# A change to a kernel

A Trainium2 kernel in raw Bass. Each change is traced through the code before it is run; then its result is given, and at the end why.

## The inputs

From the reference program:

~~~python
kernel_name = 'mk_macaron_d2_jaxref_r8_cc1d8a'
~~~

The reference program's inputs, by name, type and shape:

~~~text
L0_attn_in_features: float32 [8, 512, 128]
L0_attn_W_q: float32 [128, 128]
L0_attn_W_k: float32 [128, 128]
L0_attn_W_v: float32 [128, 128]
L0_attn_W_o: float32 [128, 128]
L0_ffn_router_w: float32 [128, 8]
L0_ffn_router_b: float32 [8]
L0_ffn_W1: float32 [8, 128, 512]
L0_ffn_b1: float32 [8, 512]
L0_ffn_W2: float32 [8, 512, 128]
L0_ffn_b2: float32 [8, 128]
L1_attn_rms_mix_w: float32 [128]
L1_attn_rms_ffn_w: float32 [128]
L1_attn_Wg: float32 [128, 128]
L1_attn_bg: float32 [128]
L1_attn_Wv: float32 [128, 128]
L1_attn_bv: float32 [128]
L1_attn_Wd: float32 [128, 128]
L1_attn_bd: float32 [128]
L1_attn_W_gate: float32 [384, 128]
L1_attn_W_up: float32 [384, 128]
L1_attn_W_out: float32 [128, 384]
L1_ffn_weight: float32 [128, 128]
L1_ffn_bias: float32 [128]
~~~

## The kernel

This version passes the check below. Parts that the changes do not touch are left out, as marked.

~~~python
from contextlib import ExitStack
import numpy as np
import concourse.bass as bass
from concourse import mybir
F32 = mybir.dt.float32
F32R = mybir.dt.float32r
BF16 = mybir.dt.bfloat16
U32 = mybir.dt.uint32
ALU = mybir.AluOpType
ACT = mybir.ActivationFunctionType
AX = mybir.AxisListType
NB = 8
S = 512
D = 128
NE = 8
NC = 4
NH = 16
NF = 3
HH = 4
NG = NH // HH
SB = 256
ORDER = [(1, (0, 1)), (1, (2, 3, 4)), (1, (5, 6, 7)), (2, (0, 1, 2)), (2, (3, 4, 5)), (2, (6, 7))]
PHASES = len(ORDER)
USES = [(m, b) for m, batches in ORDER for b in batches]
UNIT = {x: q for q, x in enumerate(USES)}
class Phase:
    def __init__(self, f):
        self.units = len(ORDER[f][1])
        self.tiles, self.blocks = self.units * S // 128, (2 * self.units * S + NE * (SB - 1)) // SB
        self.unit, self.tile, self.block = 0, 0, 0
        if f:
            p = PHASE[f - 1]
            self.unit, self.tile, self.block = p.unit + p.units, p.tile + p.tiles, p.block + p.blocks
PHASE = []
for _f in range(PHASES):
    PHASE.append(Phase(_f))
OF_UNIT = [f for f in range(PHASES) for _ in range(PHASE[f].units)]
OF_TILE = [f for f in range(PHASES) for _ in range(PHASE[f].tiles)]
OF_BLOCK = [f for f in range(PHASES) for _ in range(PHASE[f].blocks)]
NBLK, NTILE = len(OF_BLOCK), len(OF_TILE)
TILES, KB = max(p.tiles for p in PHASE), max(p.blocks for p in PHASE)
SLOTS = KB * SB
ZR = 5
TAIL_LANE = (0, 1, 0, 2, 3, 1, 0, 2)
TAILS = max(TAIL_LANE) + 1
def lane_before(b):
    return max([p for p in range(b) if TAIL_LANE[p] == TAIL_LANE[b]], default=-1)
WROW = 2048 + 2
WR = 4
PR = 10
SG = 4
YR = 5
QR = 3
NEG = -1.0e38
MAGIC = 1.5 * 2.0 ** 23
SCALE = 8.0 ** -0.5
POOL_BANKS = (0, 1, 3, 4, 6, 7)
STAGES = {
    "sload": ("S0.1+7", [], 1),
    "split": ("G1.4 A1 D1.2 S0.1+8", [], 1),
    "wquant": ("D0.85 A0.2 D1.4 D1.3 P0.34 A0.25", [(4, 5)], 1),
    "prep": ("D1.3 G1.1 D0.15 A1.6 P0.57 A0.5 P0.8 D1.4 A0.2 D1.2", [(4, 5), (6, 7)], 2),
    "route": ("P0.23 D4.8", [(0, 1)], 1),
    "scat": ("G2.1+3", [], 1),
# ... lines 65 to 88 left out
SLACK = 0.1
def last_tile(f):
    return PHASE[f].tile + PHASE[f].tiles - 1
def last_block(f):
    return PHASE[f].block + PHASE[f].blocks - 1
# ... lines 94 to 135 left out
        ring = [("val", (u - PR // 2) // 5, (0, 0, 1, 1, 2)[(u - PR // 2) % 5])]
# ... lines 137 to 169 left out
    before, after = {}, {}
    for (stage, _, _), queue in queues.items():
# ... lines 172 to 207 left out
        stage, _, engine = key
# ... lines 209 to 223 left out
class Flow:
    def __init__(self, sems, steps, lane_of=None):
        self.sems, self.steps, self.count = sems, {s: i for i, s in enumerate(steps.split())}, [0] * len(sems)
        self.lane_of = lane_of
    def place(self, u, name):
        if self.lane_of:
            lane = self.lane_of[u]
            return lane, self.lane_of[:u].count(lane) * len(self.steps) + self.steps[name]
        lane = u % len(self.sems)
        return lane, u // len(self.sems) * len(self.steps) + self.steps[name]
    def step(self, u, name):
        lane, n = self.place(u, name)
        assert self.count[lane] == n, (name, u, self.count, n)
        self.count[lane] += 1
        return self.sems[lane], 1
    def at(self, u, name):
        lane, n = self.place(u, name)
        return self.sems[lane], n + 1
class Waits:
    def __init__(self, e):
        self.e, self.seen = e, {}
    def wait_ge(self, sem, n):
        if self.seen.get(id(sem), 0) < n:
            self.e.wait_ge(sem, n)
            self.seen[id(sem)] = n
def build(nc, a, out):
    ctx = ExitStack()
    with ctx:
        def sb(name, shape, dt=F32):
            return ctx.enter_context(nc.sbuf_tensor(name, shape, dt))
        def sem(name):
            return ctx.enter_context(nc.semaphore(name))
        def flow(name, steps, lanes=1, lane_of=None):
            return Flow([sem(f"{name}_{i}") for i in range(lanes)], steps, lane_of)
        def tail_flow(name, steps):
            return flow(name, steps, TAILS, TAIL_LANE)
        bank = [ctx.enter_context(nc.psum_tensor(f"bank{i}", [128, 512], F32)) for i in range(8)]
# ... lines 261 to 267 left out
        hlo = [sb(f"hlo{i}", [128, 2, SB], F32R) for i in range(4)]
        yb = [sb(f"yb{i}", [128, SB]) for i in range(2)]
        yt = [sb(f"yt{i}", [128, SB // 128, 128]) for i in range(2)]
        yg = [sb(f"yg{i}", [128, 2, 128]) for i in range(YR)]
        Qs = [sb(f"Qs{i}", [128, HH // 2, S], F32R) for i in range(QR)]
        Ks = [sb(f"Ks{i}", [128, HH // 2, S], F32R) for i in range(QR)]
        P = sb("P", [128, PR, S])
# ... lines 275 to 282 left out
        wqk = sb("wqk", [D, 4, D])
        wv = sb("wv", [D, D])
        wo = sb("wo", [D, D])
        rot = sb("rot", [D, 2, S])
        wg3 = sb("wg3", [D, 3, D])
        wga, wup = sb("wga", [D, 384]), sb("wup", [D, 384])
        wout = sb("wout", [128, NF, D])
        wdT = sb("wdT", [D, D])
        ident = sb("ident", [128, 128])
        identb = sb("identb", [128, 128], BF16)
        mask = sb("mask", [128, 128], BF16)
        tri, ones = sb("tri", [128, 128], BF16), sb("ones", [128, 128], BF16)
        small = sb("small", [128, 504])
        iota = small[:, 32:40]
        b3, mixw, ffnw = small[:, 40:43], small[:, 43:44], small[:, 44:45]
        slots, kth, part = small[:, 45:49], small[:, 0:KB], small[:, 64:65]
        go_on, bt = small[:, 65:65 + 8 * TILES], small[:, 193:193 + 2 * NE].rearrange("p (e c) -> p e c", e=NE)
        biasb = small[:, 233:361]
        hb3, mhalf, hbias = small[:, 361:364], small[:, 364:368], small[:, 368:496]
        one8 = small[:, 496:504]
        rwt, rwr, rw0 = sb("rwt", [D, NE]), sb("rwr", [D, NE]), sb("rw0", [D, NE])
        o1, o2, cb = sb("o1", [128, TILES, 8]), sb("o2", [128, TILES, 8]), sb("cb", [128, TILES, 8], BF16)
        gate = sb("gate", [128, NB, 2, 4])
        rt = sb("rt", [128, 5, 8 * TILES])
        rs = sb("rs", [128, 24 + KB + 2 * TILES + 32])
        rk = sb("rk", [128, KB, 8])
        pos = sb("pos", [128, 2, 2, TILES], U32)
        ei = sb("ei", [128, 2, KB], U32)
        sm_a, sm_m = sb("sm_a", [128, 44]), sb("sm_m", [128, 104])
        sm_p, sm_f = [sb(f"sm_p{i}", [128, 144]) for i in range(2)], [sb(f"sm_f{i}", [128, 112]) for i in range(TAILS)]
        ix = [sb(f"ix{i}", [128, 4, 8], U32) for i in range(2)]
        qd = nc.dram_tensor("q_scratch", [2, NH, 32, S], F32, kind="Internal").ap()
        kd = nc.dram_tensor("k_scratch", [2, NH, 32, S], F32, kind="Internal").ap()
        wd = nc.dram_tensor("w_scratch", [NE * 128, WROW], F32, kind="Internal").ap()
        zd = [nc.dram_tensor(f"z_scratch{i}", [SLOTS, D], F32, kind="Internal").ap() for i in range(2)]
        yd = [nc.dram_tensor(f"y_scratch{i}", [SLOTS, D], F32, kind="Internal").ap() for i in range(2)]
        l_first, l_const, l_att, l_late, l_zero = (sem(n) for n in ("l_first", "l_const", "l_att", "l_late", "l_zero"))
        l_x = [sem(f"l_x{b}") for b in range(NB)]
        l_raw = [sem(f"l_raw{n}") for n in range(SG)]
# ... lines 322 to 325 left out
        s_y = [sem("s_y0"), sem("s_y1")]
        l_yg = [sem(f"l_yg{n}") for n in range(YR)]
        s_qk = [sem("s_qk0"), sem("s_qk1")]
        l_stack = [sem(f"l_stack{n}") for n in range(QR)]
# ... lines 330 to 363 left out
        def flat(ap):
            return ap.rearrange("p j c -> p (j c)")
        def blocks(ap):
            return ap.rearrange("p (j c) -> p j c", c=128)
        def shared(stage, u, k, i=0):
            return bank[bank_of[stage, u, k][i]][:, :]
        def follow(engine, stages):
            live = {}
            for _, stage, u, k, by in rows:
                if by == engine:
                    if (stage, u) not in live:
                        live[stage, u] = stages[stage](u)
                    next(live[stage, u])
            assert all(next(part, None) is None for part in live.values())
        def stat_views(sm_):
            st = sm_[:, 0:24].rearrange("p (j c) -> p j c", c=6)
            mv = sm_[:, 24:32].rearrange("p (j c) -> p j c", c=2)
            return st, mv, sm_[:, 32:36], sm_[:, 36:40], sm_[:, 40:44]
        M = sm_m[:, 40:56].rearrange("p (j h) -> p j h", j=4)
# ... lines 383 to 385 left out
        def x_ready(w, q):
            m, b = USES[q]
            if m == 1:
                w.wait_ge(l_x[b], 16)
            else:
                w.wait_ge(*d_head.at(b, "x"))
        def slots_written(w, f):
            w.wait_ge(s_slot[f % 2], 32 * sum(PHASE[g].tiles for g in range(f % 2, f + 1, 2)))
        def pieces(e_):
            return e_[:, 0:2048].rearrange("p (a h c) -> p a h c", a=2, h=2)
        def last_row(n):
            return flat((tb[1][2], tb[1][3], tb[1][4], tb[0][4])[n % SG])
        def sync_program(e):
            w = Waits(e)
            def begin():
                e.dma_start(xs[:, 0, :, :], a["x"][0]).then_inc(l_x[0], 16)
                e.dma_start(ident[:, :], a["ident"]).then_inc(l_first, 16)
                e.dma_start(small[:, 0:361], a["small"]).then_inc(l_first, 16)
                e.dma_start(rw0[:, :], a["rwt"]).then_inc(l_first, 16)
                e.dma_start(rwr[:, :], a["rwr"]).then_inc(l_first, 16)
                e.dma_start(xs[:, 1, :, :], a["x"][1]).then_inc(l_x[1], 16)
                e.dma_start(flat(tb[1][0])[:, 0:128], a["tri"]).then_inc(l_const, 16)
                e.dma_start(flat(tb[1][1])[:, 0:128], a["mask"]).then_inc(l_const, 16)
                e.dma_start(flat(tb[0][1])[:, 0:128], a["wt"]).then_inc(l_const, 16)
                w.wait_ge(*p_init.at(0, "zero"))
                for f in range(2):
                    for i in range(0, SLOTS, 1024):
                        n = min(1024, SLOTS - i)
                        e.dma_start(zd[f][i:i + n].rearrange("(p j) d -> p j d", p=128), zeros[:, 0:n // 128, :]).then_inc(l_zero, 16)
                w.wait_ge(l_first, 64)
                e.dma_start(wd[:, 2048:WROW].rearrange("(e p) c -> p e c", p=128), bt).then_inc(s_bias, 16)
            def later():
                for b in range(2, NB):
                    e.dma_start(xs[:, b, :, :], a["x"][b]).then_inc(l_x[b], 16)
                e.dma_start(wqk[:, :, :], a["wqk"]).then_inc(l_att, 16)
                e.dma_start(wv[:, :], a["wv"]).then_inc(l_att, 16)
                e.dma_start(rot[:, :, :], a["rot"]).then_inc(l_att, 16)
                e.dma_start(wo[:, :], a["wo"]).then_inc(l_att, 16)
                e.dma_start(wg3[:, :, :], a["wg3"]).then_inc(l_late, 16)
                e.dma_start(wga[:, :], a["wga"]).then_inc(l_late, 16)
                e.dma_start(wup[:, :], a["wup"]).then_inc(l_late, 16)
                e.dma_start(wout[:, :, :], a["wout"]).then_inc(l_late, 16)
            def sload(n):
                if n >= SG:
                    w.wait_ge(*d_split.at(n - SG, "lo"))
                e.dma_start(P[:, 2 * (n % SG):2 * (n % SG) + 2, :], a["w12"][n]).then_inc(l_raw[n % SG], 16)
                e.dma_start(last_row(n), a["wr"][n]).then_inc(l_raw[n % SG], 16)
                if n == 3:
                    later()
                yield
            def split(n):
                w.wait_ge(*d_split.at(n, "lo"))
                e.dma_start(wd[128 * n:128 * n + 128, 0:2048], wt[n % WR][:, 0:2048].bitcast(F32)).then_inc(s_w[n % WR], 16)
                yield
            def zin(u):
                f = OF_BLOCK[u]
                k = u - PHASE[f].block
                w.wait_ge(l_zero, 160)
                slots_written(w, f)
                if u >= 2:
                    w.wait_ge(*t_zin.at(u - 2, "z"))
                e.dma_start(zin_b[u % 2][:, :, :], zd[f % 2][SB * k:SB * k + SB].rearrange("(p j) d -> p j d", p=128)
                            ).then_inc(l_zin[u % 2], 16)
                yield
            def yout(u):
                f = OF_BLOCK[u]
                k = u - PHASE[f].block
                w.wait_ge(*a_yout.at(u, "t"))
                e.dma_start(yd[f % 2][SB * k:SB * k + SB].rearrange("(p j) d -> p j d", p=128), yt[u % 2][:, :, :]
                            ).then_inc(s_y[u % 2], 16)
                yield
            def wload(u):
# ... lines 458 to 460 left out
                if u == 0:
                    w.wait_ge(s_bias, 16)
                    for n in range(WR):
                        w.wait_ge(s_w[n], 16 * (NE // WR))
                if u >= WR:
                    w.wait_ge(*t_res.at(2 * (u - WR) + 1, "y"))
                    w.wait_ge(*a_yout.at(u - WR, "y"))
                row = e.value_load(ei[0:1, f % 2, k:k + 1], min_val=0, max_val=128 * (NE - 1))
                e.dma_start(wt[u % WR][:, :].bitcast(F32), wd[bass.DynSlice(row, 128), :]).then_inc(l_wt[u % WR], 16)
                yield
            def proj(b):
                par = b % 2
                for i, dst in enumerate((qd, kd)):
                    if b >= 2:
                        for n in range(NG * (b - 2), NG * (b - 1)):
                            w.wait_ge(l_stack[n % QR], 64 * (n // QR + 1))
                    w.wait_ge(*a_proj.at(b, ("qh", "kh")[i]))
                    w.wait_ge(*d_proj.at(b, ("ql", "kl")[i]))
                    for r in range(4):
                        low = (r // 2, r % 2)[i]
                        e.dma_start(dst[par, :, 8 * r:8 * r + 8, :], (ab[3], ab[0])[low][:, :]).then_inc(s_qk[par], 16)
                    yield
# ... lines 483 to 495 left out
            def mrow(n):
                q_ = Qs[n % QR]
                w.wait_ge(*a_row.at(n, "m"))
                w.wait_ge(l_stack[n % QR], 64 * (n // QR + 1))
                for h in range(HH):
                    p0 = 64 * (h % 2) + 32
                    e.dma_start(q_[p0:p0 + 2, h // 2, :].bitcast(F32), mr[2 * h:2 * h + 2, :].bitcast(F32)).then_inc(l_row[n % 2], 16)
                yield
            def mxb(b):
                w.wait_ge(*d_mx[1].at(b, "x"))
                e.dma_start(out[b], xs[:, b, :, :]).then_inc(s_out, 16)
                yield
# ... lines 508 to 512 left out
        def tensor_program(e):
            w = Waits(e)
            freed = {}
            def mm(o, lhs, rhs, start, stop, **kw):
                return e.matmul(o, lhs, rhs, start=start, stop=stop, **kw)
            def take(stage, u, k, *readers):
                for bk, reader in zip(bank_of[stage, u, k], readers, strict=True):
                    if bk in freed:
                        w.wait_ge(*freed[bk])
                    freed[bk] = reader
                return bank[bk][:, :]
            def turn(o, src):
                for j in range(src.shape[1]):
                    t = e.transpose(o[:, j * 128:(j + 1) * 128], src[:, j, :], ident[:, :])
                return t
            def prep(q):
                z, lane = zb[:, q % ZR, :, :], q % 2
                w.wait_ge(l_first, 64)
                w.wait_ge(*a_prep.at(q, "z"))
                w.wait_ge(*p_init.at(0, "zero"))
# ... lines 533 to 541 left out
            def route(f):
                o = take("route", f, 0, d_route.at(f, "p"))
                T = PHASE[f].tiles
                for q in range(PHASE[f].unit, PHASE[f].unit + PHASE[f].units):
                    w.wait_ge(*d_prep.at(q, "c"))
                w.wait_ge(*d_init.at(0, "tri"))
                c = cb[:, 0:T, :].rearrange("p j e -> p (j e)")
                mm(o[:, 0:8 * T], tri[:, :], c, True, False, skip_group_check=True)
                mm(o[:, 8 * T:16 * T], ones[:, :], c, False, True, skip_group_check=True).then_inc(*t_route.step(f, "n"))
                yield
            def zin(u):
                o = take("zin", u, 1, d_zin.at(u, "lo"))
                w.wait_ge(l_zin[u % 2], 16 * (u // 2 + 1))
                turn(o, zin_b[u % 2][:, :, :]).then_inc(*t_zin.step(u, "z"))
                yield
# ... lines 557 to 585 left out
            def yout(u):
                o = take("yout", u, 1, a_yout.at(u, "t"))
                w.wait_ge(*a_yout.at(u, "y"))
                turn(o, yb[u % 2][:, :].rearrange("p (j c) -> p j c", c=128)).then_inc(*t_yout.step(u, "t"))
                yield
# ... lines 591 to 607 left out
            def pair(lhs, h, n, cols):
                return lhs[n % QR][64 * (h % 2):64 * (h % 2) + 34, h // 2, cols]
# ... lines 610 to 614 left out
                def scores(a_, qb, col, start):
                    for s_ in range(2):
                        o, h, width, at = shared("maxi", i, 0, s_), 2 * a_ + s_, 128 * (qb + 1), (64 * s_, 0)
                        lhs, rhs = pair(Qs, h, n, slice(qb * 128, (qb + 1) * 128))[0:32], pair(Ks, h, n, slice(0, width))[0:32]
                        if qb:
                            mm(o[:, col:col + width], lhs, rhs, start, False, skip_group_check=True, tile_position=at)
                        else:
                            mm(o[:, col - 128:col + 128].rearrange("p (a c) -> p a c", a=2), lhs,
                               rhs.unsqueeze(1).to_broadcast([32, 2, 128]), start, False, skip_group_check=True, tile_position=at)
                def diags(*cols):
                    for s_ in range(2):
                        for col in cols:
                            t = mm(shared("maxi", i, 0, s_)[:, col:col + 128], identb[:, :], mask[:, :], False, True,
                                   skip_group_check=True)
                    return t
# ... lines 630 to 643 left out
            def mrow(n):
                o = take("mrow", n, 1, a_row.at(n, "m"))
                w.wait_ge(*d_row.at(n, "lo"))
                for j in range(4):
                    t = e.transpose(o[0:2 * HH, j * 128:(j + 1) * 128], M2[:, j, :, :].rearrange("p h c -> p (h c)"), ident[:, :])
                t.then_inc(*t_row.step(n, "t"))
                yield
# ... lines 651 to 654 left out
                def scores(a_, j, col, start):
                    for s_ in range(2):
                        o, h, at = shared("scor", i, 0, s_), 2 * a_ + s_, (64 * s_, 0)
                        lhs, rhs = pair(Ks, h, n, slice(j * 128, (j + 1) * 128)), pair(Qs, h, n, slice(j * 128, S))
                        if j < 3:
                            t = mm(o[:, col:col + S - 128 * j], lhs, rhs, start, True, skip_group_check=True, tile_position=at)
                        else:
                            t = mm(o[:, col - 128:col + 128].rearrange("p (a c) -> p a c", a=2), lhs,
                                   rhs.unsqueeze(1).to_broadcast([34, 2, 128]), start, True, skip_group_check=True,
                                   tile_position=at)
                    return t
# ... lines 666 to 678 left out
                def pv(i, j, k, col):
                    w.wait_ge(*p_sc.at((10 * n + k) // 2, f"m{k % 2}"))
                    return mm(v_bank[32 * i:32 * i + 16, j * 128:S], va[:, j, 4 * g + i, :],
                              P[:, (10 * n + k) % PR, col:col + S - 128 * j], j == 0, j == 2, skip_group_check=True)
# ... lines 683 to 705 left out
            def heads(b):
                o = take("heads", b, 0, a_head.at(b, "h"))
                w.wait_ge(*d_val.at(NG * b + 3, "h"))
                turn(o, hd[:, :, :]).then_inc(*t_head.step(b, "h"))
                yield
                o = take("heads", b, 2, d_head.at(b, "x"))
                w.wait_ge(*a_head.at(b, "h"))
                for j in range(4):
                    t = mm(o[:, j * 128:(j + 1) * 128], ob[:, j * 128:(j + 1) * 128], wo[:, :], j == 0, j == 3,
                           skip_group_check=True)
                t.then_inc(*t_head.step(b, "o"))
                yield
            def wquant(_):
                o = take("wquant", 0, 4, a_wq.at(0, "w"))
                w.wait_ge(*d_wq.at(0, "o"))
                e.transpose(o[:, 0:128], tb[0][0][:, 0, :], ident[:, :]).then_inc(*t_wq.step(0, "w"))
                yield
# ... lines 723 to 737 left out
            def gated(b):
                T = lane_t[TAIL_LANE[b]]
# ... lines 740 to 778 left out
        def vector_program(e):
            w = Waits(e)
            def begin():
                w.wait_ge(l_first, 64)
                e.memset(mhalf, -0.5)
                e.memset(one8, 1.0)
                e.memset(rt[:, 0, :], 0.0)
                e.tensor_scalar(hb3, b3, 0.5, None, ALU.mult)
                e.tensor_scalar(hbias, biasb, 0.5, None, ALU.mult)
                e.tensor_copy(identb[:, :], ident[:, :]).then_inc(*d_init.step(0, "identb"))
                e.tensor_tensor(rwt[:, :], rw0[:, :], rwr[:, :], ALU.subtract).then_inc(*d_init.step(0, "rw"))
                e.memset(ones[:, :], 1.0).then_inc(*d_init.step(0, "half"))
            def later():
                w.wait_ge(l_const, 48)
                e.tensor_copy(mask[:, :], tb[1][1][:, 0, :]).then_inc(*d_init.step(0, "mask"))
                e.tensor_copy(tri[:, :], tb[1][0][:, 0, :]).then_inc(*d_init.step(0, "tri"))
                e.memset(v_bank[:, :], 0.0).then_inc(*d_init.step(0, "bank"))
                for i in range(QR):
                    e.memset(Ks[i][32:34, :, :].bitcast(F32), 1.0)
                    t = e.memset(Ks[i][96:98, :, :].bitcast(F32), 1.0)
                t.then_inc(*d_init.step(0, "keys"))
            def stats(src, sm_, f, u, names):
                st, mv, ve, _, _ = stat_views(sm_)
                for j in range(4):
                    t = e.bn_stats(st[:, j, :], src[:, j, :])
                t.then_inc(*f.step(u, names[0]))
                w.wait_ge(*f.at(u, names[0]))
                for j in range(4):
                    t = e.bn_aggr(mv[:, j, :], st[:, j, :])
                t.then_inc(*f.step(u, names[1]))
            def shift(sm_, f, u):
                _, mv, ve, _, _ = stat_views(sm_)
                w.wait_ge(*f.at(u, "agg"))
                e.tensor_scalar(ve, mv[:, :, 1], 1e-5, None, ALU.add).then_inc(*f.step(u, "eps"))
            def minus(sm_, f, p, u):
                _, mv, _, rs_, nm = stat_views(sm_)
                w.wait_ge(*p.at(u, "rs"))
                e.scalar_tensor_tensor(out=nm, in0=mv[:, :, 0], scalar=-1.0, in1=rs_, op0=ALU.mult, op1=ALU.mult
                                       ).then_inc(*f.step(u, "nm"))
            def split(n):
                hi, lo = (pieces(wt[n % WR])[:, :, h, :] for h in range(2))
                w.wait_ge(*a_split.at(n, "hi"))
                e.tensor_tensor(lo, P[:, 2 * (n % SG):2 * (n % SG) + 2, :], hi.bitcast(F32), ALU.subtract
                                ).then_inc(*d_split.step(n, "lo"))
                yield
            def prep(q):
# ... lines 825 to 854 left out
                w.wait_ge(*a_prep.at(q, "e"))
                e.tensor_scalar(dd, ee, 1.0, None, ALU.add).then_inc(*f.step(q, "den"))
                w.wait_ge(*f.at(q, "den"))
                e.reciprocal(g1, dd).then_inc(*f.step(q, "rec"))
                w.wait_ge(*f.at(q, "rec"))
                e.tensor_scalar(g1, g1, 0.5, None, ALU.mult).then_inc(*f.step(q, "g1"))
                w.wait_ge(*f.at(q, "g1"))
                e.tensor_tensor(g2, ee, g1, ALU.mult).then_inc(*f.step(q, "g2"))
                if fq:
                    w.wait_ge(*d_route.at(fq - 1, "p2"))
                    w.wait_ge(*t_route.at(fq - 1, "n"))
                e.tensor_tensor(o1[:, tiles, :], io, fx[:, :, 0:1].to_broadcast([128, 4, 8]), ALU.is_equal).then_inc(*f.step(q, "o1"))
                e.tensor_tensor(o2[:, tiles, :], io, fx[:, :, 1:2].to_broadcast([128, 4, 8]), ALU.is_equal).then_inc(*f.step(q, "o2"))
                w.wait_ge(*f.at(q, "o2"))
                e.tensor_tensor(cb[:, tiles, :], o1[:, tiles, :], o2[:, tiles, :], ALU.add).then_inc(*f.step(q, "c"))
                yield
            def route(f):
                g, o, T = d_route, shared("route", f, 0), PHASE[f].tiles
                by_j = lambda ap: ap[:, 0:8 * T].rearrange("p (j e) -> p j e", e=8)
                by_e = lambda ap: ap.rearrange("p (e j) -> p e j", e=8)[:, :, 0:T]
                tot, inc, base, ps, m_ = (rt[:, i, :] for i in range(5))
                n_, ends, start, fl = rs[:, 0:8], rs[:, 8:16], rs[:, 16:24], rs[:, 24:24 + KB]
                pf = rs[:, 24 + KB:24 + KB + 2 * TILES].rearrange("p (a j) -> p a j", a=2)[:, :, 0:T]
                c4 = rs[:, 24 + KB + 2 * TILES:].rearrange("p (e k) -> p e k", e=8)
                def then(t, name):
                    t.then_inc(*g.step(f, name))
                    w.wait_ge(*g.at(f, name))
                w.wait_ge(*t_route.at(f, "n"))
                if f:
                    w.wait_ge(*g.at(f - 1, "ei"))
                if f >= 2:
                    w.wait_ge(*t_res.at(2 * last_block(f - 2) + 1, "y"))
                    w.wait_ge(*d_comb.at(last_tile(f - 2), "y2"))
                w.wait_ge(*d_init.at(0, "half"))
                then(e.tensor_copy(by_e(tot), by_j(o[:, 8 * T:16 * T]).rearrange("p j e -> p e j")), "t")
                then(e.tensor_tensor_scan(inc, go_on, tot, 0.0, ALU.mult, ALU.add), "i")
                then(e.tensor_tensor(c4, by_e(inc)[:, :, T - 1:T].to_broadcast([128, 8, 4]),
                                     slots.unsqueeze(1).to_broadcast([128, 8, 4]), ALU.is_gt), "c")
                then(e.tensor_reduce(n_, c4, AX.X, ALU.add), "n")
                then(e.tensor_tensor_scan(ends, one8, n_, 0.0, ALU.mult, ALU.add), "e")
                then(e.tensor_tensor(start, ends, n_, ALU.subtract), "s")
                then(e.scalar_tensor_tensor(out=by_e(base), in0=start.unsqueeze(2).to_broadcast([128, 8, T]),
                                            scalar=float(SB), in1=by_e(inc), op0=ALU.mult, op1=ALU.add), "b")
                then(e.tensor_tensor(by_e(base), by_e(base), by_e(tot), ALU.subtract), "b2")
                then(e.tensor_tensor(by_j(ps), by_j(o[:, 0:8 * T]), by_e(base).rearrange("p e j -> p j e"), ALU.add), "p")
                for k, oh in ((1, o1), (2, o2)):
                    then(e.tensor_tensor(by_j(m_), oh[:, 0:T, :], by_j(ps), ALU.mult), f"m{k}")
                    then(e.tensor_reduce(pf[:, k - 1, :], by_j(m_), AX.X, ALU.add), f"p{k}")
                then(e.tensor_copy(pos[:, f % 2, :, 0:T], pf), "pos")
                then(e.tensor_tensor(rk[:, :, :], ends.unsqueeze(1).to_broadcast([128, KB, 8]),
                                     kth.unsqueeze(2).to_broadcast([128, KB, 8]), ALU.is_le), "k")
                then(e.tensor_reduce(fl, rk[:, :, :], AX.X, ALU.add), "k2")
                then(e.tensor_scalar(fl, fl, 7.0, 128.0, ALU.min, ALU.mult), "k3")
                e.tensor_scalar(ei[:, f % 2, :], fl, part, None, ALU.add).then_inc(*g.step(f, "ei"))
                yield
            def zin(u):
                z = zh[u % 2]
                w.wait_ge(*a_zin.at(u, "hi"))
                e.tensor_tensor(z[:, 1, :], shared("zin", u, 1)[:, 0:SB], z[:, 0, :].bitcast(F32), ALU.subtract
                                ).then_inc(*d_zin.step(u, "lo"))
                yield
            def hid(s):
                w.wait_ge(*a_hid.at(s, "hi"))
                if s >= 4:
                    w.wait_ge(*t_res.at(s - 4, "y"))
                e.scalar_tensor_tensor(out=hlo[s % 4][:, :, :].rearrange("p c t -> p (c t)"), in0=shared("hid", s, 0), scalar=0.0,
                                       in1=hhi[s % 4][:, :, :].rearrange("p c t -> p (c t)").bitcast(F32), op0=ALU.max,
                                       op1=ALU.subtract).then_inc(*d_hid.step(s, "lo"))
                yield
            def comb(t):
                q, j = divmod(t, 4)
                m, b = USES[q]
                x, g = xs[:, b, j, :], gate[:, b, :, j:j + 1]
                w.wait_ge(l_yg[t % YR], 32 * (t // YR + 1))
                w.wait_ge(*d_prep.at(q, "c"))
                x_ready(w, q)
# ... lines 931 to 971 left out
            def maxi(i):
                n, k = divmod(i, 5)
                w.wait_ge(*t_max.at(i, "s"))
                if n:
                    w.wait_ge(*d_row.at(n - 1, "m"))
                for s_ in range(2):
                    e.tensor_reduce(bn_m[:, k, s_, :], blocks(shared("maxi", i, 0, s_)), AX.X, ALU.max
                                    ).then_inc(*d_max.step(i, f"m{s_}"))
                    yield
# ... lines 981 to 1011 left out
            def heads(b):
                w.wait_ge(*t_head.at(b, "o"))
                w.wait_ge(*d_comb.at(4 * UNIT[1, b] + 3, "y2"))
                x = xs[:, b, :, :]
                e.tensor_tensor(x, x, blocks(shared("heads", b, 2)), ALU.add).then_inc(*d_head.step(b, "x"))
                yield
            def scaled(f, u_, src, sm_, n):
                am, sc, rcp = sm_[:, 64:64 + n], sm_[:, 80:80 + n], sm_[:, 96:96 + n]
                e.tensor_reduce(am, src, AX.X, ALU.max, apply_absolute_value=True).then_inc(*f.step(u_, "am"))
                w.wait_ge(*f.at(u_, "am"))
                e.tensor_scalar(sc, am, 1.0 / 7.5, 1e-30, ALU.mult, ALU.max).then_inc(*f.step(u_, "sc"))
                w.wait_ge(*f.at(u_, "sc"))
                e.reciprocal(rcp, sc).then_inc(*f.step(u_, "rc"))
# ... lines 1025 to 1082 left out
            def gated(b):
# ... lines 1084 to 1094 left out
                w.wait_ge(*f.at(b, "t2"))
                e.tensor_scalar(t_, t_, 1e-6, None, ALU.add).then_inc(*f.step(b, "t3"))
                yield
                w.wait_ge(*a_ga.at(b, "v"))
# ... lines 1099 to 1116 left out
                w.wait_ge(*f.at(b, "t5"))
                e.tensor_scalar(t_, t_, 1e-6, None, ALU.add).then_inc(*f.step(b, "t6"))
                yield
                for c in range(NF):
# ... lines 1121 to 1142 left out
        def scalar_program(e):
            w = Waits(e)
            def norm(dst, src, sm_, n=D):
                _, _, _, rs_, nm = stat_views(sm_)
                for j in range(4):
                    t = e.activation(dst[:, j, 0:n], src[:, j, 0:n], ACT.Identity, bias=nm[:, j:j + 1], scale=rs_[:, j:j + 1])
                return t
            def split(n):
                w.wait_ge(*p_split.at(n, "w"))
                if n >= WR:
                    w.wait_ge(s_w[n % WR], 16 * (n // WR))
                e.activation(pieces(wt[n % WR])[:, :, 0, :], P[:, 2 * (n % SG):2 * (n % SG) + 2, :], ACT.Copy
                             ).then_inc(*a_split.step(n, "hi"))
                yield
            def prep(q):
# ... lines 1158 to 1160 left out
                if q >= ZR:
                    slots_written(w, OF_UNIT[q - ZR])
                norm(zb[:, q % ZR, :, :], xs[:, b, :, :], sm_, D - 1).then_inc(*f.step(q, "z"))
                yield
                w.wait_ge(*t_prep.at(q, "z"))
# ... lines 1166 to 1172 left out
            def zin(u):
                w.wait_ge(*t_zin.at(u, "z"))
                if u >= 2:
                    w.wait_ge(*t_hid.at(2 * (u - 2) + 1, "h"))
                e.activation(zh[u % 2][:, 0, :], shared("zin", u, 1)[:, 0:SB], ACT.Copy).then_inc(*a_zin.step(u, "hi"))
                yield
            def hid(s):
                w.wait_ge(*t_hid.at(s, "h"))
                if s >= 4:
                    w.wait_ge(*t_res.at(s - 4, "y"))
                e.activation(hhi[s % 4][:, :, :].rearrange("p c t -> p (c t)"), shared("hid", s, 0), ACT.Relu
                             ).then_inc(*a_hid.step(s, "hi"))
                yield
            def yout(u):
                w.wait_ge(*t_res.at(2 * u + 1, "y"))
                if u >= 2:
                    w.wait_ge(*t_yout.at(u - 2, "t"))
                e.activation(yb[u % 2][:, :], y_bank[:, 0:SB], ACT.Identity, bias=wt[u % WR][:, 2048:2049].bitcast(F32)
                             ).then_inc(*a_yout.step(u, "y"))
                yield
                w.wait_ge(*t_yout.at(u, "t"))
                if u >= 2:
                    w.wait_ge(s_y[u % 2], 16 * (u // 2))
                e.activation(flat(yt[u % 2]), shared("yout", u, 1)[:, 0:SB], ACT.Copy).then_inc(*a_yout.step(u, "t"))
                yield
            def proj(b):
# ... lines 1199 to 1215 left out
            def mrow(n):
                w.wait_ge(*t_row.at(n, "t"))
                if n:
                    w.wait_ge(l_row[(n - 1) % 2], 64 * ((n - 1) // 2 + 1))
                e.activation(mr[:, :], shared("mrow", n, 1)[0:2 * HH, :], ACT.Copy).then_inc(*a_row.step(n, "m"))
                yield
            def scor(i):
                w.wait_ge(*t_sc.at(i, "s"))
                if i >= PR // 2:
                    w.wait_ge(*t_val.at((i - PR // 2) // 5, ("p0", "p0", "p1", "p1", "p2")[(i - PR // 2) % 5]))
                else:
                    w.wait_ge(*d_split.at(NE - 1, "lo"))
                    w.wait_ge(l_zero, 160)
                for s_ in range(2):
                    e.activation(P[:, (2 * i + s_) % PR, :], shared("scor", i, 0, s_), ACT.Exp, scale=SCALE
                                 ).then_inc(*a_sc.step(i, f"e{s_}"))
                    yield
            def val(n):
                w.wait_ge(*t_val.at(n, "p2"))
                if n:
                    w.wait_ge(*t_val.at(n - 1, "t"))
                if n and n % NG == 0:
                    w.wait_ge(*t_head.at(n // NG - 1, "o"))
                e.activation(ob[:, :], v_bank[:, :], ACT.Copy).then_inc(*a_val.step(n, "o"))
                yield
            def heads(b):
                w.wait_ge(*t_head.at(b, "h"))
                w.wait_ge(*t_val.at(NG * b + 3, "t"))
                e.activation(ob[:, :], shared("heads", b, 0), ACT.Copy).then_inc(*a_head.step(b, "h"))
                yield
            def wquant(_):
                w.wait_ge(*d_wq.at(0, "u"))
                e.activation(tb[0][1][:, 0, :], tb[0][2][:, 0, :], ACT.Abs).then_inc(*a_wq.step(0, "abs"))
                yield
                w.wait_ge(*t_wq.at(0, "w"))
                e.activation(wdT[:, :], shared("wquant", 0, 4)[:, 0:128], ACT.Copy).then_inc(*a_wq.step(0, "w"))
                yield
# ... lines 1253 to 1271 left out
            def gated(b):
# ... lines 1273 to 1287 left out
                w.wait_ge(*t_ga.at(b, "g"))
                e.activation(flat(T[1]), shared("gated", b, 8), ACT.Tanh, bias=hb3[:, 0:1], scale=0.5).then_inc(*f.step(b, "g"))
                yield
                w.wait_ge(*t_ga.at(b, "v"))
                e.activation(flat(T[3]), shared("gated", b, 10), ACT.Tanh, bias=b3[:, 1:2]).then_inc(*f.step(b, "v"))
                yield
                w.wait_ge(*t_ga.at(b, "d"))
                e.activation(flat(T[4]), shared("gated", b, 12), ACT.Tanh, bias=hb3[:, 2:3], scale=0.5).then_inc(*f.step(b, "d"))
                yield
                w.wait_ge(*p_ga.at(b, "rs3"))
# ... lines 1298 to 1304 left out
                for c in range(NF):
# ... lines 1306 to 1309 left out
                    yield
            w.wait_ge(l_first, 64)
            w.wait_ge(*d_init.at(0, "half"))
            follow("A", {"split": split, "prep": prep, "zin": zin, "hid": hid, "yout": yout, "proj": proj, "mrow": mrow,
                         "scor": scor, "val": val, "heads": heads, "wquant": wquant, "mxa": mx(0), "mxb": mx(1), "gated": gated})
        def gpsimd_program(e):
            w = Waits(e)
            def root(sm_):
                _, _, ve, rs_, _ = stat_views(sm_)
                return e.tensor_tensor(rs_, ve, mhalf, ALU.pow)
            def prep(q):
                w.wait_ge(*d_prep.at(q, "eps"))
                root(sm_p[q % 2]).then_inc(*p_prep.step(q, "rs"))
                yield
            def split(n):
                raw = P[:, 2 * (n % SG), :]
                w.wait_ge(l_raw[n % SG], 32 * (n // SG + 1))
                e.tensor_tensor(raw, raw, last_row(n), ALU.subtract).then_inc(*p_split.step(n, "w"))
                yield
            def scat(t):
                f = OF_TILE[t]
                i, q = t - PHASE[f].tile, t // 4
                w.wait_ge(*d_route.at(f, "pos"))
                w.wait_ge(l_zero, 160)
                for k in range(2):
                    e.indirect_dma_start(zd[f % 2], bass.IndirectOffsetOnAxis(ap=pos[:, f % 2, k, i:i + 1], axis=0),
                                         zb[:, q % ZR, i % 4, :], None).then_inc(s_slot[f % 2], 16)
                yield
            def comb(t):
                f = OF_TILE[t]
                i = t - PHASE[f].tile
                for n in range(2):
                    w.wait_ge(s_y[n], 16 * ((last_block(f) + 2 - n) // 2))
                if t >= YR:
                    w.wait_ge(*d_comb.at(t - YR, "y2"))
                for k in range(2):
                    e.indirect_dma_start(yg[t % YR][:, k, :], None, yd[f % 2][0:SB * PHASE[f].blocks],
                                         bass.IndirectOffsetOnAxis(ap=pos[:, f % 2, k, i:i + 1], axis=0)).then_inc(l_yg[t % YR], 16)
                yield
            def proj(b):
                w.wait_ge(*d_proj.at(b, "eps"))
                root(sm_a).then_inc(*p_proj.step(b, "rs"))
                yield
                for c in "qk":
                    w.wait_ge(*d_proj.at(b, c + "s"))
                    e.tensor_tensor(ab[2][:, :], ab[2][:, :], ab[0][:, :], ALU.add).then_inc(*p_proj.step(b, c))
                    yield
            def scor(i):
                step = (0, 0, 384, 384, 256)[i % 5]
                for s_ in range(2):
                    p = P[:, (2 * i + s_) % PR, :]
                    w.wait_ge(*a_sc.at(i, f"e{s_}"))
                    if step:
                        v, pattern = blocks(p)[:, 0:step // 128 + 1:step // 128, :], [[0, 2], [1, 128]]
                    else:
                        v, pattern = p[:, 0:128], [[1, 128]]
                    e.affine_select(out=v, in_=v, compare_op=ALU.is_ge, fill=0.0, base=0, channel_multiplier=-1, pattern=pattern
                                    ).then_inc(*p_sc.step(i, f"m{s_}"))
                    yield
            def mx(v):
                def run(b):
                    f, sm_, T, x = p_mx[v], sm_f[TAIL_LANE[b]], lane_t[TAIL_LANE[b]], xs[:, b, :, :]
                    wide = lambda ap: flat(ap).rearrange("p (n c) -> p n c", c=32)
                    w.wait_ge(*d_mx[v].at(b, "eps"))
                    root(sm_).then_inc(*f.step(b, "rs"))
                    yield
                    w.wait_ge(*d_mx[v].at(b, "rc"))
# ... lines 1377 to 1384 left out
                    yield
                    e.tensor_tensor(x, x, hbias.unsqueeze(1).to_broadcast([128, 4, 128]), ALU.add).then_inc(*f.step(b, "x"))
                    yield
                return run
            def gated(b):
                f, sm_, T, x = p_ga, sm_f[TAIL_LANE[b]], lane_t[TAIL_LANE[b]], xs[:, b, :, :]
                w.wait_ge(*d_ga.at(b, "eps"))
                root(sm_).then_inc(*f.step(b, "rs"))
                yield
                w.wait_ge(*d_ga.at(b, "t3"))
                e.tensor_tensor(sm_[:, 48:52], sm_[:, 44:48], mhalf, ALU.pow).then_inc(*f.step(b, "rs2"))
                yield
                w.wait_ge(*d_ga.at(b, "t6"))
                w.wait_ge(*a_ga.at(b, "n"))
                e.tensor_tensor(sm_[:, 48:52], sm_[:, 44:48], mhalf, ALU.pow).then_inc(*f.step(b, "rs3"))
                yield
                w.wait_ge(*d_ga.at(b, "z2"))
                e.tensor_tensor(x, x, T[0][:, :, :], ALU.add).then_inc(*f.step(b, "x"))
                yield
            e.memset(zb[:, :, :, D - 1:D], 1.0)
            e.memset(zeros, 0.0).then_inc(*p_init.step(0, "zero"))
            for i in range(2):
                e.memset(Va[i][:, :, :, 9:16], 0.0)
# ... lines 1408 to 1412 left out
        zeros = P[:, 8:10, :].rearrange("p a (j d) -> p (a j) d", d=128)
        block = ctx.enter_context(nc.Block())
        @block.sync
        def _(e):
            sync_program(e)
        @block.tensor
        def _(e):
            tensor_program(e)
        @block.vector
        def _(e):
            vector_program(e)
        @block.scalar
        def _(e):
            scalar_program(e)
        @block.gpsimd
        def _(e):
            gpsimd_program(e)
def constants():
    dim = np.arange(4, dtype=np.float32)
    pos = np.minimum(np.arange(S), 255).astype(np.float32)
    inv = (10000.0 ** (-2.0 * dim / 8)).astype(np.float32)
    ang = pos[:, None] * inv[None, :]
    sin, cos = np.sin(ang).T, np.cos(ang).T
    rot = np.zeros((128, 2, S), np.float32)
    for p in range(128):
        i = (p % 8) // 2
        rot[p, 0] = cos[i]
        rot[p, 1] = sin[i] if p % 2 else -sin[i]
    ident = np.eye(128, dtype=np.float32)
    q, k = np.arange(128)[:, None], np.arange(128)[None, :]
    mask = np.where(k > q, np.float32(NEG), np.float32(0.0)).astype(np.float32)
    tri = (q < k).astype(np.float32)
    return rot, ident, mask, tri
def kernel(**inputs):
    import concourse.bacc as _bacc
    from concourse import mybir as _mybir
    from concourse.bass_utils import run_bass_kernel_spmd as _run
    g = {k: np.asarray(v) for k, v in inputs.items()}
    rot, ident, mask, tri = constants()
    swap = np.arange(128) ^ 1
    Wq, Wk = g["L0_attn_W_q"], g["L0_attn_W_k"]
    small = np.zeros((128, 361), np.float32)
    small[:, 32:40] = np.arange(8)[None, :]
    small[:, 40] = g["L1_attn_bg"]
    small[:, 41] = g["L1_attn_bv"]
    small[:, 42] = g["L1_attn_bd"]
    small[:, 43] = g["L1_attn_rms_mix_w"]
    small[:, 44] = g["L1_attn_rms_ffn_w"]
    small[:, 45:49] = SB * np.arange(4)[None, :]
    small[:, 0:KB] = np.arange(KB)[None, :]
    small[:, 64] = np.arange(128)
    small[:, 65:65 + 8 * TILES] = (np.arange(8 * TILES) % TILES != 0)[None, :]
    small[:, 193:193 + 2 * NE:2] = g["L0_ffn_b2"].T
    small[:, 233:361] = g["L1_ffn_bias"][None, :]
    def in_last(w, last):
        return np.concatenate([w[..., :D - 1, :], last[..., None, :]], -2)
    def spread(w):
        return in_last(np.repeat(w[..., D - 1:, :], D, -2), np.zeros_like(w[..., 0, :]))
    w1 = in_last(g["L0_ffn_W1"], g["L0_ffn_b1"])
    w2 = g["L0_ffn_W2"].reshape(NE, NC, 128, D).transpose(0, 2, 1, 3).reshape(NE, 128, 512)
    arrays = {
        "x": g["L0_attn_in_features"].reshape(NB, 4, 128, D).transpose(0, 2, 1, 3),
        "wqk": np.stack([Wq.T, Wq[swap].T, Wk.T, Wk[swap].T], 1),
        "wv": g["L0_attn_W_v"].T,
        "wo": g["L0_attn_W_o"].T,
        "rwt": in_last(g["L0_ffn_router_w"], g["L0_ffn_router_b"]),
        "rwr": spread(g["L0_ffn_router_w"]),
        "wr": spread(g["L0_ffn_W1"]),
        "w12": np.stack([w1, w2], 2),
        "wg3": np.stack([g["L1_attn_Wg"].T, g["L1_attn_Wv"].T, g["L1_attn_Wd"].T], 1),
        "wga": g["L1_attn_W_gate"].T,
        "wup": g["L1_attn_W_up"].T,
        "wout": g["L1_attn_W_out"].T.reshape(NF, 128, D).transpose(1, 0, 2),
        "wt": g["L1_ffn_weight"],
        "small": small, "rot": rot, "ident": ident, "mask": mask, "tri": tri,
    }
    arrays = {"in_" + k: np.ascontiguousarray(v) for k, v in arrays.items()}
    nc = _bacc.Bacc("TRN2", target_bir_lowering=False, num_devices=1)
    aps = {k[3:]: nc.dram_tensor(k, v.shape, _mybir.dt.from_np(v.dtype), kind="ExternalInput").ap()
           for k, v in arrays.items()}
    out = nc.dram_tensor("out_dram", (NB, 128, 4, D), _mybir.dt.float32, kind="ExternalOutput").ap()
# ... lines 1494 to 1497 left out
~~~

## The check

Each version is built for the chip and then run in the instruction-level simulator with its race detector on. The run must end, and the outputs must be finite and agree with the reference within bounds. A version can fail by a data race, a semaphore race, a deadlock, NaN or inf, wrong values, a read of memory that it has not written, or a refusal by the build. The simulator fills memory that was never written with NaN and refuses most reads of bytes that still belong to an earlier tile. The race detector takes semaphore waits and drains, with what follows from them, as order. Queue order serves between TensorE's matmuls and transposes, except in the row-tile case below; on another engine it does not order a compute instruction's write after an earlier compute instruction's read, whatever the distance. It also counts as data races, when nothing orders them, two engines on one PSUM bank and 32-partition quadrant, reads included; two matmuls from different row tiles of one tiling mode into one bank and quadrant; and two Pool instructions in which different Q7 cores both read or both write the same 16 partitions, the cores being counted from each operand's start partition. A wait on an engine's compute instruction covers its earlier compute instructions. Most reads of SBUF or PSUM bytes last written under another tensor's name are refused, padding included.

## Change 1, to the kernel above

~~~diff
--- before.py
+++ after.py
@@ -19,7 +19,7 @@
 HH = 4
 NG = NH // HH
 SB = 256
-ORDER = [(1, (0, 1)), (1, (2, 3, 4)), (1, (5, 6, 7)), (2, (0, 1, 2)), (2, (3, 4, 5)), (2, (6, 7))]
+ORDER = [(1, (0, 1)), (1, (2, 3, 4, 5, 6, 7)), (2, (0, 1, 2, 3)), (2, (4, 5, 6, 7))]
 PHASES = len(ORDER)
 USES = [(m, b) for m, batches in ORDER for b in batches]
 UNIT = {x: q for q, x in enumerate(USES)}
@@ -40,7 +40,8 @@
 NBLK, NTILE = len(OF_BLOCK), len(OF_TILE)
 TILES, KB = max(p.tiles for p in PHASE), max(p.blocks for p in PHASE)
 SLOTS = KB * SB
-ZR = 5
+GO = 65 + 8 * TILES
+ZR = 6
 TAIL_LANE = (0, 1, 0, 2, 3, 1, 0, 2)
 TAILS = max(TAIL_LANE) + 1
 def lane_before(b):
@@ -49,7 +50,7 @@
 WR = 4
 PR = 10
 SG = 4
-YR = 5
+YR = 4
 QR = 3
 NEG = -1.0e38
 MAGIC = 1.5 * 2.0 ** 23
@@ -292,18 +293,17 @@
         identb = sb("identb", [128, 128], BF16)
         mask = sb("mask", [128, 128], BF16)
         tri, ones = sb("tri", [128, 128], BF16), sb("ones", [128, 128], BF16)
-        small = sb("small", [128, 504])
+        small = sb("small", [128, GO + 288])
         iota = small[:, 32:40]
         b3, mixw, ffnw = small[:, 40:43], small[:, 43:44], small[:, 44:45]
         slots, kth, part = small[:, 45:49], small[:, 0:KB], small[:, 64:65]
-        go_on, bt = small[:, 65:65 + 8 * TILES], small[:, 193:193 + 2 * NE].rearrange("p (e c) -> p e c", e=NE)
-        biasb = small[:, 233:361]
-        hb3, mhalf, hbias = small[:, 361:364], small[:, 364:368], small[:, 368:496]
-        one8 = small[:, 496:504]
+        go_on, bt = small[:, 65:GO], small[:, GO:GO + 2 * NE].rearrange("p (e c) -> p e c", e=NE)
+        biasb, hb3, mhalf = small[:, GO + 16:GO + 144], small[:, GO + 144:GO + 147], small[:, GO + 148:GO + 152]
+        hbias, one8 = small[:, GO + 152:GO + 280], small[:, GO + 280:GO + 288]
         rwt, rwr, rw0 = sb("rwt", [D, NE]), sb("rwr", [D, NE]), sb("rw0", [D, NE])
-        o1, o2, cb = sb("o1", [128, TILES, 8]), sb("o2", [128, TILES, 8]), sb("cb", [128, TILES, 8], BF16)
+        o1, o2, cb = sb("o1", [128, TILES, 8], BF16), sb("o2", [128, TILES, 8], BF16), sb("cb", [128, TILES, 8], BF16)
         gate = sb("gate", [128, NB, 2, 4])
-        rt = sb("rt", [128, 5, 8 * TILES])
+        rt = sb("rt", [128, 3, 8 * TILES])
         rs = sb("rs", [128, 24 + KB + 2 * TILES + 32])
         rk = sb("rk", [128, KB, 8])
         pos = sb("pos", [128, 2, 2, TILES], U32)
@@ -400,7 +400,7 @@
             def begin():
                 e.dma_start(xs[:, 0, :, :], a["x"][0]).then_inc(l_x[0], 16)
                 e.dma_start(ident[:, :], a["ident"]).then_inc(l_first, 16)
-                e.dma_start(small[:, 0:361], a["small"]).then_inc(l_first, 16)
+                e.dma_start(small[:, 0:GO + 144], a["small"]).then_inc(l_first, 16)
                 e.dma_start(rw0[:, :], a["rwt"]).then_inc(l_first, 16)
                 e.dma_start(rwr[:, :], a["rwr"]).then_inc(l_first, 16)
                 e.dma_start(xs[:, 1, :, :], a["x"][1]).then_inc(l_x[1], 16)
@@ -440,7 +440,7 @@
             def zin(u):
                 f = OF_BLOCK[u]
                 k = u - PHASE[f].block
-                w.wait_ge(l_zero, 160)
+                w.wait_ge(l_zero, 32 * -(-SLOTS // 1024))
                 slots_written(w, f)
                 if u >= 2:
                     w.wait_ge(*t_zin.at(u - 2, "z"))
@@ -872,7 +872,8 @@
                 g, o, T = d_route, shared("route", f, 0), PHASE[f].tiles
                 by_j = lambda ap: ap[:, 0:8 * T].rearrange("p (j e) -> p j e", e=8)
                 by_e = lambda ap: ap.rearrange("p (e j) -> p e j", e=8)[:, :, 0:T]
-                tot, inc, base, ps, m_ = (rt[:, i, :] for i in range(5))
+                tot, inc, base = (rt[:, i, :] for i in range(3))
+                ps, m_ = inc, tot
                 n_, ends, start, fl = rs[:, 0:8], rs[:, 8:16], rs[:, 16:24], rs[:, 24:24 + KB]
                 pf = rs[:, 24 + KB:24 + KB + 2 * TILES].rearrange("p (a j) -> p a j", a=2)[:, :, 0:T]
                 c4 = rs[:, 24 + KB + 2 * TILES:].rearrange("p (e k) -> p e k", e=8)
@@ -1225,7 +1226,7 @@
                     w.wait_ge(*t_val.at((i - PR // 2) // 5, ("p0", "p0", "p1", "p1", "p2")[(i - PR // 2) % 5]))
                 else:
                     w.wait_ge(*d_split.at(NE - 1, "lo"))
-                    w.wait_ge(l_zero, 160)
+                    w.wait_ge(l_zero, 32 * -(-SLOTS // 1024))
                 for s_ in range(2):
                     e.activation(P[:, (2 * i + s_) % PR, :], shared("scor", i, 0, s_), ACT.Exp, scale=SCALE
                                  ).then_inc(*a_sc.step(i, f"e{s_}"))
@@ -1330,7 +1331,7 @@
                 f = OF_TILE[t]
                 i, q = t - PHASE[f].tile, t // 4
                 w.wait_ge(*d_route.at(f, "pos"))
-                w.wait_ge(l_zero, 160)
+                w.wait_ge(l_zero, 32 * -(-SLOTS // 1024))
                 for k in range(2):
                     e.indirect_dma_start(zd[f % 2], bass.IndirectOffsetOnAxis(ap=pos[:, f % 2, k, i:i + 1], axis=0),
                                          zb[:, q % ZR, i % 4, :], None).then_inc(s_slot[f % 2], 16)
@@ -1451,7 +1452,7 @@
     rot, ident, mask, tri = constants()
     swap = np.arange(128) ^ 1
     Wq, Wk = g["L0_attn_W_q"], g["L0_attn_W_k"]
-    small = np.zeros((128, 361), np.float32)
+    small = np.zeros((128, GO + 144), np.float32)
     small[:, 32:40] = np.arange(8)[None, :]
     small[:, 40] = g["L1_attn_bg"]
     small[:, 41] = g["L1_attn_bv"]
@@ -1462,8 +1463,8 @@
     small[:, 0:KB] = np.arange(KB)[None, :]
     small[:, 64] = np.arange(128)
     small[:, 65:65 + 8 * TILES] = (np.arange(8 * TILES) % TILES != 0)[None, :]
-    small[:, 193:193 + 2 * NE:2] = g["L0_ffn_b2"].T
-    small[:, 233:361] = g["L1_ffn_bias"][None, :]
+    small[:, GO:GO + 2 * NE:2] = g["L0_ffn_b2"].T
+    small[:, GO + 16:GO + 144] = g["L1_ffn_bias"][None, :]
     def in_last(w, last):
         return np.concatenate([w[..., :D - 1, :], last[..., None, :]], -2)
     def spread(w):
~~~

### Trace

1. The diff, hunk by hunk.
- `ORDER`: four phases of 2, 6, 4, 4 units instead of six of at most 3. Touches `tiles`, `blocks`, `TILES`, `KB`, `SLOTS`, `zd`, `yd`, `pos`, `ei`, `rs`, `rk`.
- `GO = 65 + 8 * TILES`; `ZR` 5 to 6 (ring `zb`).
- `YR` 5 to 4 (ring `yg`, semaphores `l_yg`).
- `small` becomes `GO + 288` wide; `bt`, `biasb`, `hb3`, `mhalf`, `hbias`, `one8` move.
- `o1`, `o2` become BF16; `rt` goes from 5 rows to 3.
- The DMA into `small` covers `0:GO + 144`.
- Three waits on `l_zero` (`zin`, `scor`, `scat`) become `32 * ceil(SLOTS / 1024)`.
- Vector `route`: `ps` aliases `inc`, `m_` aliases `tot`.
- Host array `small` follows the new offsets.

2. Sizes. Tiles are 4 per unit: 8, 24, 16, 16. Blocks are `(1024 * units + 2040) // 256`: 15, 31, 23, 23. So `TILES` = 24, `KB` = 31, `SLOTS` = 7936, `GO` = 257. Before: `TILES` 12, `KB` 19, `SLOTS` 4864. `kth = small[:, 0:31]` ends below `iota` at column 32. The route matmuls write columns up to `16 * T` = 384, inside one bank of 512.

3. `l_zero`. The zero loop runs i = 0, 1024, ..., 7168: 8 DMAs for each f, the last with n = 768 (6 rows of `zeros`). The total is 16 × 16 = 256, and `32 * 8` = 256 is the full count. The old constant agrees with the formula: 5 × 32 = 160.

4. Offsets in `small`. `go_on` 65:257, `bt` 257:273, `biasb` 273:401, `hb3` 401:404, `mhalf` 405:409, `hbias` 409:537, `one8` 537:545. The DMA writes 0:401, and the host fills the same columns. `begin` writes `hb3`, `mhalf`, `hbias`, `one8` by memset or `tensor_scalar`. Column 404 is unwritten and belongs to no view. No two views overlap.

5. BF16 `o1`, `o2`. They hold `is_equal` results, 0 or 1, exact in bf16. `tensor_tensor(by_j(m_), oh[:, 0:T, :], by_j(ps), ALU.mult)` now mixes a bf16 and an fp32 input. The Trainium skill, page "VectorE: DVE Perf Modes", gives the engine's compute as fp32 internally, and all three operands start at partition 0 in SBUF. The product is exact.

6. `ZR` = 6. Scalar `prep` for q ≥ 6 waits for `slots_written(w, OF_UNIT[q - 6])`. Units per phase: 0-1, 2-7, 8-11, 12-15. A cycle arises only if unit q waits for its own phase. q = 6, 7 wait for phase 0; q = 8..11 wait for units 2..5, phase 1; q = 12, 13 for phase 1; q = 14, 15 for phase 2. Each is an earlier phase. `YR` = 4 is used alike in the gather (`t - YR`, `t % YR`) and in `l_yg[t % YR], 32 * (t // YR + 1)`.

7. `ps = inc`. The last read of `inc` is step "b", which `then` waits for, before step "p" writes `ps`. Step "p" reads PSUM and `base` only. The next phase's scan `tensor_tensor_scan(inc, go_on, tot, ...)` rewrites all 192 columns after waiting for "ei" of f − 1. Order and values hold here.

8. `m_ = tot`, ordering. The last read of `tot` is "b2", waited for before "m1". The next write of `tot`, step "t", follows the wait on "ei". No race.

9. `m_ = tot`, values. Question: does the scan read columns of `tot` that step "t" leaves alone? `by_e(tot)` writes columns e·24 + j for j < T; the scan reads all 192. Before the change those gap columns kept the 0.0 of `e.memset(rt[:, 0, :], 0.0)`. Now `by_j(m_)` writes columns 0:8T of the same row.
- Phase 0, T = 8: the gaps are zero; afterwards columns 0:64 hold the masked positions of "m2".
- Phase 1, T = 24: step "t" overwrites all 192 columns. Afterwards all 192 hold masked positions.
- Phases 2 and 3, T = 16: columns e·24 + 16..23 hold stale positions during the scan.
The scan computes state × `go_on` + `tot`, and `go_on` is 0 at every column divisible by 24, so the state restarts at each expert. The stale columns come after j = 15 in each segment and alter only `inc` at j ≥ 16. Readers use `by_e(inc)`, cut to `0:T`, and column `T - 1`. The stale values are finite, so the product with 0 is 0. The suspicion is closed by the reset in `go_on`.

10. Block count per expert. `c4` compares each expert's total with `slots`, which the host fills with `SB * np.arange(4)` = 0, 256, 512, 768. `n_` sums four flags, so it is at most 4: room for 1024 assignments per expert. The diff leaves `slots` and the width 4 of `c4` unchanged. Question: does a phase now exceed that?
- Old phases: at most 3 × 512 × 2 = 3072 assignments over 8 experts, mean 384.
- New phase 1: 6 × 512 × 2 = 6144, mean 768. An expert passes 1024 when it takes more than a sixth of the assignments, against an even share of an eighth. Phases 2 and 3 have mean 512 and need twice the even share.
With fixed router weights and a bias, shares are not even; sampling noise is small against 768, so the weights decide. The inputs are not printed, so the overflow is likely rather than certain.

11. The consequence of an overflow. Suppose expert e has 1100 assignments. `n_` = 4, `ends` and `start` of e + 1 advance by 4 blocks only. `base` + rank gives positions up to start·256 + 1099, so 76 rows land in the first block of e + 1, on rows that e + 1 also fills. In `scat` the indirect DMAs of different tiles write `zd[f % 2]` with increments on `s_slot` and no wait between them. Two writes to one row are therefore unordered. The Trainium skill, page "DMA: Bandwidth & Descriptors", states that nothing orders DMAs across the engines but the completion semaphore, and that an index repeated within one DMA keeps one writer's data. If the detector compares the actual rows, it reports a race. Were it to take the whole tensor as footprint, these same unwaited DMAs would already be flagged, so for a kernel that passes it either compares rows or does not compare these writes. Otherwise those tokens pass through the wrong expert's weights by `ei`, finite but wrong. Positions stay in range: starts only shrink, and the highest row is below 31 × 256.

12. Space. `zb` grows by 2048 bytes, `yg` shrinks by 1024, `rt` goes from 1920 to 2304, `small` grows by 164, `rk` by 384, `pos`, `ei`, `rs`, `cb` by about 620; `o1`, `o2` are unchanged in bytes. Net growth is about 2.5 KiB. The total cannot be formed, since lines 261 to 282 are partly left out.

13. The timetable, `follows`, `prep`, `res` and `comb` are partly left out; how they absorb the longer phase cannot be traced.

14. Weighing. Steps 3 to 9 close. The open fault is the cap of four blocks in step 10, which depends on the router's balance in the six-unit phase. If met, it shows first as colliding scatter writes to `zd[1]`, before any output is compared; wrong values follow only if those writes go unflagged. A pass needs every expert under 1025 assignments. The forecast is a failure, with the race slightly behind wrong values only if indirect writes are not compared by row; the collision being the earlier event, the race is ranked first.

Verdict before the run: it fails with a data race (chance of passing: 30 in 100).

### Result

The version failed with a data race.

~~~text
RaceCondition: Single-core race (core 0)
WRITE(z_scratch1) without proper synchronization with prior op WRITE(z_scratch1) that updates s_slot1 to 32, but this WRITE only waited on s_slot1 >= 0. Both are SDMA packets (numbered per (queue, engine) ring, over the whole run, in the order their producers registered them): prior is packet #17 on SWDGE queue 0 (qPoolDynamic) engine 5; current is packet #50 on SWDGE queue 0 (qPoolDynamic) engine 0: different SDMA engines of one queue, and nothing but a waited semaphore orders packets across engines. Remedy: wait the earlier DMA's semaphore before issuing the later one, or keep every packet o [cut]
Prior Instruction I-16981 :  PL DMACopy out=[dt.float32@z_scratch1_set:[[128, 7936], [1, 128]]] in=[dt.float32@zb_set+1024:[[3072, 128], [1, 128]], dt.uint32@pos_set+72:[[96, 128], [1, 1]], R[Pool_last_index_16979]] queue=qPoolDynamic mode=Copy oob_is_err=True cce_op=AluOpType.bypass single_packet=False ant_dge_precooked=False  update:S[s_slot1]+=16
Current Instruction I-17080 :  PL DMACopy out=[dt.float32@z_scratch1_set:[[128, 7936], [1, 128]]] in=[dt.float32@zb_set+128:[[3072, 128], [1, 128]], dt.uint32@pos_set+65:[[96, 128], [1, 1]], R[Pool_last_index_17078]] queue=qPoolDynamic mode=Copy oob_is_err=True cce_op=AluOpType.bypass single_packet=False ant_dge_precooked=False  update:S[s_slot1]+=16
~~~

## Trying a fix

Steps 10 and 11 found it. Both writes are phase 1: `pos_set+72` is tile 0, k = 1; `pos_set+65` is tile 17, k = 0, unwaited on `s_slot1`. Repair: count all 6 × 512 / 256 = 12 possible blocks per expert, with `c4` in `rk`, idle then.

~~~diff
--- before.py
+++ after.py
@@ -42,4 +42,5 @@
 SLOTS = KB * SB
 GO = 65 + 8 * TILES
+CAP = max(p.units for p in PHASE) * S // SB
 ZR = 6
 TAIL_LANE = (0, 1, 0, 2, 3, 1, 0, 2)
@@ -297,5 +298,5 @@
         iota = small[:, 32:40]
         b3, mixw, ffnw = small[:, 40:43], small[:, 43:44], small[:, 44:45]
-        slots, kth, part = small[:, 45:49], small[:, 0:KB], small[:, 64:65]
+        slots, kth, part = small[:, 45:45 + CAP], small[:, 0:KB], small[:, 64:65]
         go_on, bt = small[:, 65:GO], small[:, GO:GO + 2 * NE].rearrange("p (e c) -> p e c", e=NE)
         biasb, hb3, mhalf = small[:, GO + 16:GO + 144], small[:, GO + 144:GO + 147], small[:, GO + 148:GO + 152]
@@ -305,5 +306,5 @@
         gate = sb("gate", [128, NB, 2, 4])
         rt = sb("rt", [128, 3, 8 * TILES])
-        rs = sb("rs", [128, 24 + KB + 2 * TILES + 32])
+        rs = sb("rs", [128, 24 + KB + 2 * TILES])
         rk = sb("rk", [128, KB, 8])
         pos = sb("pos", [128, 2, 2, TILES], U32)
@@ -877,5 +878,5 @@
                 n_, ends, start, fl = rs[:, 0:8], rs[:, 8:16], rs[:, 16:24], rs[:, 24:24 + KB]
                 pf = rs[:, 24 + KB:24 + KB + 2 * TILES].rearrange("p (a j) -> p a j", a=2)[:, :, 0:T]
-                c4 = rs[:, 24 + KB + 2 * TILES:].rearrange("p (e k) -> p e k", e=8)
+                c4 = rk[:, 0:CAP, :].rearrange("p k e -> p e k")
                 def then(t, name):
                     t.then_inc(*g.step(f, name))
@@ -890,6 +891,6 @@
                 then(e.tensor_copy(by_e(tot), by_j(o[:, 8 * T:16 * T]).rearrange("p j e -> p e j")), "t")
                 then(e.tensor_tensor_scan(inc, go_on, tot, 0.0, ALU.mult, ALU.add), "i")
-                then(e.tensor_tensor(c4, by_e(inc)[:, :, T - 1:T].to_broadcast([128, 8, 4]),
-                                     slots.unsqueeze(1).to_broadcast([128, 8, 4]), ALU.is_gt), "c")
+                then(e.tensor_tensor(c4, by_e(inc)[:, :, T - 1:T].to_broadcast([128, 8, CAP]),
+                                     slots.unsqueeze(1).to_broadcast([128, 8, CAP]), ALU.is_gt), "c")
                 then(e.tensor_reduce(n_, c4, AX.X, ALU.add), "n")
                 then(e.tensor_tensor_scan(ends, one8, n_, 0.0, ALU.mult, ALU.add), "e")
@@ -1460,5 +1461,5 @@
     small[:, 43] = g["L1_attn_rms_mix_w"]
     small[:, 44] = g["L1_attn_rms_ffn_w"]
-    small[:, 45:49] = SB * np.arange(4)[None, :]
+    small[:, 45:45 + CAP] = SB * np.arange(CAP)[None, :]
     small[:, 0:KB] = np.arange(KB)[None, :]
     small[:, 64] = np.arange(128)
~~~

A token names an expert at most once, so 3072 rows bound an expert and 12 flags suffice; positions then differ, within 31 blocks. `slots` ends at column 57, below `part` at 64. `c4` is read and waited for before step "k" rewrites `rk`, and `rs` shrinks by 128 bytes. What remains is a second fault in phases 2 and 3 or in the left-out timetable, which the race hid. A pass is more likely than not. Chance of passing: 76 in 100.

The patched version passed the check.

The pass confirms the cure: ranks now stay inside their own expert's blocks, so rows differ without added waits. It keeps the phases, the aliases and the new ring lengths (`ZR` longer, `YR` shorter), and gives up no overlap. Likely only, since that part of `prep` is left out: the two experts of a token are distinct, on which the bound of 3072 rests. Moving `c4` into `rk` was not tested alone, and the patched version was not run on a chip.

## Why change 1 failed

Being issued on one queue does not order DMAs across engines; the remedy that the message gives, and that the Trainium skill's page "DMA: Bandwidth & Descriptors" also gives, is to wait for the earlier DMA's semaphore. `scat` puts no wait between its scatters, so it relies on distinct rows in `pos`. The earlier kernel had the same cap of 1024 rows per expert with at most 1536 tokens a phase, so only its inputs kept its rows from colliding.

A chip would be harmed too: two tokens share one row and one is lost.

The trace in hindsight. Step 10 decided it by finding the cap; step 11 followed it to the colliding scatters. The overflow rested on a guess about router balance, since the inputs are not printed.

One clause of step 9 is false: "those gap columns kept the 0.0". In the old last phase, T = 8 with `TILES` = 12, columns j = 8..11 of each expert held the previous phase's totals. The step's finding stands. Step 14's "A pass needs every expert under 1025 assignments" is too strict: expert 7 has no successor to run into, and the `ALU.min` with 7.0 in step "k3" gives the blocks past its end its own weights, so an overflow of that expert alone would collide with nothing.

The result settles that the detector reports colliding indirect writes. The patched version keeps the aliases, the BF16 tiles and `ZR` = 6, which bears out the findings of steps 5 to 9 in the simulator. Its pass also settles the doubts of steps 12 and 13 on space and left-out lines, with `rs` 128 bytes per partition smaller than in the failing version.

To carry over. When a change puts more tokens into a routing phase, recompute the worst-case rows per expert and compare it with every fixed count in the position arithmetic, such as a threshold table four wide.
